# A change to a kernel

A Trainium2 kernel in raw Bass. Each change is traced through the code before it is run; then its result is given, and at the end why.

## The inputs

The reference program's inputs, by name, type and shape:

~~~text
x: float32 [4, 512, 512]
ctx_512: float32 [4, 512, 128]
L0_xattn_W_k: float32 [128, 128]
L0_xattn_b_k: float32 [128]
L0_xattn_ln_gamma: float32 [512]
L0_xattn_ln_beta: float32 [512]
L0_ffn_Wg: float32 [8, 512]
L0_ffn_W1: float32 [8, 352, 512]
L0_ffn_W2: float32 [8, 352, 512]
L0_ffn_W3: float32 [8, 512, 352]
~~~

## The kernel

This version passes the check below. Parts that the changes do not touch are left out, as marked.

~~~python
from contextlib import ExitStack
import numpy as np
import concourse.bass as bass
from concourse import mybir
ALU = mybir.AluOpType
ACT = mybir.ActivationFunctionType
F32, F16, BF16, I32, U32 = mybir.dt.float32, mybir.dt.float16, mybir.dt.bfloat16, mybir.dt.int32, mybir.dt.uint32
AX = mybir.AxisListType
P = 128
B, N, D = 4, 512, 512
C = 128
E, H = 8, 352
T = B * N
TPB = N // P
G = T // P
DC = D // P
HCH = [(0, 128), (128, 128), (256, 96)]
HC = len(HCH)
TOPK = 2
NT = (TOPK * T + E * (P - 1)) // P
NQ = NT + 1
ROW = D + 4
XEPS, SEPS = 1e-5, 1e-6
NTHR = T // P
W12N, W3N = DC * 2 * H, HC * D
WH = W12N // 2
EARLY = 2
XAHEAD = 8
FIRST = -3
W3_ORDER = (4, 5, 6, 7, 0, 1, 2, 3)
W3_LOAD_SLOT = (11, 12, 13, 14, 14, 15, 15, 16)
WARM_GATHER = 36
WARM_ROWS = 10
WARM_DRAIN = 6
WARM_SLOT = 4
WARM_LATE = 12
WARM_START = 55
PART = (0, G - TPB, G)
GROUPS = ((0, 4), (4, 4), (8, 4), (12, 2), (14, 2))
NG = len(GROUPS)
NSCALE = 2.0 ** 10
WSCALE = 2.0 ** 15
def wait(eng, sem, value):
    if isinstance(value, int) and value <= 0:
        return
    eng.wait_ge(sem, value)
def build(nc, x, xT, ctxT, wkT, bk, gamma, beta, wgT, w12, w3, out):
    ctx = ExitStack()
    with ctx:
        def sb(name, shape, dt=F32):
            return ctx.enter_context(nc.sbuf_tensor(name, shape, dt))
        def sem(name):
            return ctx.enter_context(nc.semaphore(name))
        bank = [ctx.enter_context(nc.psum_tensor(f"bank{i}", [P, 512], F32)) for i in range(8)]
        n_table = nc.dram_tensor("n_table", [T, ROW], F32, kind="Internal").ap()
# ... lines 56 to 60 left out
        xT_s = stage[:, 0:DC * N]
# ... lines 62 to 86 left out
        iota = sb("iota", [P, P])
        thr = sb("thr", [P, NTHR])
        tok1 = sb("tok1", [P, G])
# ... lines 90 to 149 left out
        qstart = sb("qstart", [P, 1])
        sel = sb("sel", [P, NQ], F16)
        tabT = sb("tabT", [P, P], F16)
        posi = sb("posi", [P, G * TOPK], I32)
        qi = sb("qi", [P, G * TOPK], I32)
        ri = sb("ri", [P, G * TOPK], I32)
        qf = sb("qf", [P, G * TOPK], F16)
        rf = sb("rf", [P, G * TOPK], F16)
        steps8 = sb("steps8", [P, P, TPB * TOPK], F16)
        tok16 = sb("tok16", [P, G, TOPK], F16)
        tfree = sb("tfree", [P, 2 * NQ])
        gidx = sb("gidx", [P, NQ], U32)
        sidx = sb("sidx", [P, NQ], U32)
        ecol = sb("ecol", [P, NQ])
        ecoli = sb("ecoli", [P, NQ], I32)
        COLS = TPB * TOPK
        oh_r = xT_s[:, 0:P * COLS].bitcast(F16).rearrange("p (a r c) -> p a r c", r=P, c=COLS)
        oh_c = xT_s[:, P * COLS:2 * P * COLS].bitcast(F16).rearrange("p (a r c) -> p a r c", r=P, c=COLS)
        cmp_t = beta_s[:, 0:NQ * E].rearrange("p (t e) -> p t e", e=E)
        zrow = prod_s
        w3junk = [Wp[:, 0:W3N].bitcast(BF16), L_s[:, :, :].rearrange("p a n -> p (a n)")[:, 0:W3N // 2].bitcast(BF16)]
        ng = [ng_s[:, k, :] for k in range(3)]
        nTm = [v[:, :].bitcast(F16) for v in (kvg_s, kv_s)]
        act_a = [L_s[:, k, 0:H] for k in range(2)]
# ... lines 174 to 204 left out
        s_dl, s_ed, s_wd, s_w1, s_w2, s_wi = [sem(n) for n in ("s_dl", "s_ed", "s_wd", "s_w1", "s_w2", "s_wi")]
        s_bn, s_mv, s_va, s_al, s_S, s_T, s_L, s_E, s_ei, s_x1 = [
            sem(n) for n in ("s_bn", "s_mv", "s_va", "s_al", "s_S", "s_T", "s_L", "s_E", "s_ei", "s_x1")]
        s_xn, s_sq, s_vd, s_vr, s_rs, s_n, s_nTp, s_nT, s_nTv, s_scp, s_top, s_ti = [
            sem(n) for n in ("s_xn", "s_sq", "s_vd", "s_vr", "s_rs", "s_n", "s_nTp", "s_nT", "s_nTv", "s_scp", "s_top", "s_ti")]
        s_r = sem("s_r")
        s_oh, s_cs, s_rank, s_cntp, s_pick, s_pos, s_rq, s_rqf, s_ohp, s_ohr, s_ohc, s_tab, s_sel, s_tabT, s_gp, s_et, s_eoff, s_esp, s_jcol = [
            sem(n) for n in ("s_oh", "s_cs", "s_rank", "s_cntp", "s_pick", "s_pos", "s_rq", "s_rqf", "s_ohp", "s_ohr", "s_ohc", "s_tab",
                             "s_sel", "s_tabT", "s_gp", "s_et", "s_eoff", "s_esp", "s_jcol")]
        s_idx, s_ohn = sem("s_idx"), sem("s_ohn")
        s_ng = [sem(f"s_ng{i}") for i in range(3)]
        s_mTp, s_mT, s_ml, s_ap, s_a, s_bp, s_h, s_hTp, s_hT, s_hl, s_yp, s_y, s_ws, s_wm = [
            sem(n) for n in ("s_mTp", "s_mT", "s_ml", "s_ap", "s_a", "s_bp", "s_h", "s_hTp", "s_hT", "s_hl", "s_yp", "s_y", "s_ws", "s_wm")]
        s_sct = sem("s_sct")
        NCONST = 21
        def hold(eng, site, *waits):
# ... lines 221 to 228 left out
        def real(b):
            return 0 <= b < B
        def row(g):
            return 0 <= g < G
        def batch_at(s, i, ahead):
            b = (s - i) // TPB + ahead
            return b if (s - i) % TPB == 0 and real(b) else None
        def by_vector(g):
            return g % 2 == 1 and g < G - TPB
        def turned_ready(eng, g):
            if by_vector(g):
                eng.wait_ge(s_nTv, sum(by_vector(i) for i in range(g + 1)))
            elif g >= 0:
                eng.wait_ge(s_nT, sum(not by_vector(i) for i in range(g + 1)))
        def score_bank(g):
            return bank[2 + g % 3] if g > G - TPB else bank[7]
        def ring_free(eng, q):
            eng.wait_ge(s_eoff, 3)
            eng.wait_ge(s_op, B)
            wait(eng, s_tab, min(q - 1, 2))
        def ybank(t):
            return bank[7] if t % 2 else bank[4]
        block = ctx.enter_context(nc.Block())
        @block.sync
        def _(eng):
# ... lines 254 to 258 left out
            def load_xT(b):
                eng.wait_ge(s_op, b)
                eng.dma_start(xT_s, xT[bass.ds(b, 1)].rearrange("a p n -> p (a n)")).then_inc(s_xT, 16)
            def load_w12(e):
                eng.dma_start(wst[e], w12[e]).then_inc(s_w[e], 16)
            for dst, src in ((ctx_s[:, 0:N], ctxT[:, 0:N]), (wk_s[:, :], wkT)):
                eng.dma_start(dst, src).then_inc(s_key, 16)
            eng.dma_start(bk_s[:, :], bk).then_inc(s_bk, 16)
            eng.dma_start(xT_s, xT[0]).then_inc(s_xT, 16)
            eng.dma_start(gam_s[:, :], gamma.to_broadcast([P, N])).then_inc(s_gam, 16)
            load_x(0)
            load_w12(0)
# ... lines 271 to 280 left out
            def slot(s):
                g = s + XAHEAD
                if TPB < g < G:
                    if g >= G - TPB:
                        eng.wait_ge(s_kvp, g - (G - TPB) + 1)
                    load_x(g)
                if s % 2 == 0 and 2 <= s // 2 + 3 < E:
                    load_w12(s // 2 + 3)
                b = batch_at(s, 0, 2)
                if b is not None:
                    load_xT(b)
                if row(s - 1):
                    g = s - 1
                    eng.wait_ge(s_x1, g + 1)
                    eng.dma_start(orows[bass.ds(g, 1)].rearrange("a p d -> (a p) d"), x_s[g]).then_inc(s_xl[g], 16)
                    eng.wait_ge(s_n, g + 1)
                    eng.dma_start(nrows[bass.ds(g, 1), :, 0:D].rearrange("a p d -> (a p) d"), n_t[g % 4]).then_inc(s_stn[g % 4], 16)
# ... lines 298 to 378 left out
            def slot(s):
                b = batch_at(s, 3, -2)
                if b is not None:
                    router_gap(b)
                if row(s + 1):
                    scale(s + 1)
                b = batch_at(s, 0, 1)
                if b is not None:
                    gamma_keys(b)
                if row(s - 2):
                    norm(s - 2)
                if s == 13:
                    eng.wait_ge(s_mp, B)
                    eng.memset(zrow[:, :], 0.0).then_inc(s_zr, 1)
                if s == 14:
                    weight_root()
# ... lines 395 to 428 left out
        def _(eng):
            eng.wait_ge(s_const, 5)
            eng.activation(spare_a[:, 0:1], half[:, :], ACT.Exp)
            def kv_evac(b):
                eng.wait_ge(s_kvp, b + 1)
                wait(eng, s_kvg, b)
                wait(eng, s_kneg, b)
                eng.activation(kv_s[:, :], bank[0][:, :], ACT.Identity, bias=bk_s[:, 0:1], accum_out=ksum[:, 0:1]).then_inc(s_kv, 1)
            def kvj_evac(b):
                eng.wait_ge(s_kvjp, b + 1)
                wait(eng, s_op, b)
                wait(eng, s_Gp, b)
                eng.activation(kvj_s[:, :, :].rearrange("p a n -> p (a n)"), bank[1][:, :], ACT.Copy).then_inc(s_kvj, 1)
            def o_evac(b):
                eng.wait_ge(s_op, b + 1)
                wait(eng, s_S, TPB * b)
                wait(eng, s_prod, b)
                eng.activation(oT_s[:, :], bank[1][:, :], ACT.Copy).then_inc(s_o, 1)
            def scaled(g):
                k = g % 2
                eng.wait_ge(s_S, g + 1)
                eng.wait_ge(s_al, g + 1)
                wait(eng, s_x1, g - 1)
                eng.activation(L_s[:, k, :], bank[2 + g % 3][:, :], ACT.Copy, scale=alpha[:, k:k + 1]).then_inc(s_T, 1)
            def turned(g):
                eng.wait_ge(s_nTp, g + 1)
                eng.wait_ge(s_scp, g + 1)
                eng.activation(nT_s[:, g % 2, :], bank[6][:, :], ACT.Copy).then_inc(s_nT, 1)
            def weigh(g):
                k = g % 2
                eng.wait_ge(s_L, g + 1)
                wait(eng, s_ei, g - 1)
                eng.activation(L_s[:, k, :], L_s[:, k, :], ACT.Exp, scale=-1.0, bias=lmin[:, k:k + 1],
                               accum_out=esum[:, k:k + 1]).then_inc(s_E, 1)
            def spread(g):
                k = g % 2
                eng.wait_ge(s_xn, g + 1)
                wait(eng, s_vd, g - 1)
                wait(eng, s_sq, g)
                eng.activation(junk[:, :], x_s[g], ACT.Square, bias=xneg[:, k:k + 1],
                               accum_out=ssq[:, k:k + 1]).then_inc(s_sq, 1)
            def slot(s):
                weight_loads(s)
                if row(s - 4) and not by_vector(s - 4):
                    turned(s - 4)
                if row(s + 1):
                    scaled(s + 1)
                if (s + 2) % 2 == 0 and 0 <= (s + 2) // 2 < E:
                    squares((s + 2) // 2)
                b = batch_at(s, 2, 2)
                if b is not None:
                    kv_evac(b)
                b = batch_at(s, 3, 2)
                if b is not None:
                    kvj_evac(b)
                if row(s - 1):
                    spread(s - 1)
                if row(s + 1):
                    weigh(s + 1)
                b = batch_at(s, 0, 1)
                if b is not None:
                    o_evac(b)
                if s in (14, 15):
                    w3_square(s - 14)
                if s == 15:
                    number(0)
                if s == 16:
                    number(1)
            def w3_square(k):
                e = W3_ORDER[k]
                eng.wait_ge(s_w3[e], 16)
                wait(eng, s_w3q, k)
                if k == 0:
                    eng.wait_ge(s_wq, E)
                if k > 1:
                    eng.wait_ge(s_x1, G)
                eng.activation(w3junk[k > 1], W3[:, e * W3N:(e + 1) * W3N], ACT.Square, accum_out=w3sq[:, e:e + 1]).then_inc(s_w3q, 1)
            def number(q):
                eng.wait_ge(s_ohp, q + 1)
                g0, m = GROUPS[q]
                a = g0 // TPB % 2
                for i in range(m):
                    cols = slice(i * TOPK, (i + 1) * TOPK)
                    eng.activation(oh_r[:, a, :, cols], oh_r[:, a, :, cols], ACT.Copy,
                                   scale=tok1[:, g0 + i:g0 + i + 1]).then_inc(s_ohn, 1)
            def router_exp(part):
                g0, g1 = PART[part], PART[part + 1]
                eng.wait_ge(s_dl, g1 // TPB)
                eng.activation(edl[:, g0:g1], dlt[:, g0:g1], ACT.Exp).then_inc(s_ed, 1)
            def squares(k):
                eng.wait_ge(s_w[k], 16)
                wait(eng, s_wq, k)
                eng.activation(wjunk, wst[k], ACT.Square, accum_out=wsq[:, k:k + 1]).then_inc(s_wq, 1)
            def w12_high(k, h):
                if k >= E:
                    return
                eng.wait_ge(s_wsc, 1)
                if k == 0:
                    eng.wait_ge(s_w3q, 2)
                wait(eng, s_lo, 2 * k - 1)
                eng.activation(Wp[:, 2 * k * W12N + h * WH:2 * k * W12N + (h + 1) * WH], wst[k][:, h * WH:(h + 1) * WH],
                               ACT.Copy, scale=wscale[:, k:k + 1]).then_inc(s_hi, 1)
            def weight_loads(n):
                for e in [e for e, at in zip(W3_ORDER, W3_LOAD_SLOT) if at == n]:
                    if e < TPB:
                        for g in range(e * W3N // D, (e + 1) * W3N // D):
                            eng.wait_ge(s_xl[g], 32)
                        eng.wait_ge(s_n, (e + 1) * W3N // D)
                    eng.dma_start(W3[:, e * W3N:(e + 1) * W3N], w3[e]).then_inc(s_w3[e], 16)
# ... lines 538 to 543 left out
            turned(G - 3)
            turned(G - 2)
            router_exp(0)
            turned(G - 1)
            w12_high(0, 0)
            w3_square(2)
            number(2)
            w12_high(0, 1)
            number(3)
            w3_square(3)
            router_exp(1)
            eng.activation(spare_a[:, 1:2], half[:, :], ACT.Silu)
            for k in range(4, E):
                w3_square(k)
            def mT_evac(t):
                if t < NT:
                    eng.wait_ge(s_mTp, t + 1)
                    wait(eng, s_bp, t - 1)
                    eng.activation(nTm[t % 2][:, 0:D], bank[5][:, :], ACT.Copy, scale=NSCALE).then_inc(s_mT, 1)
            def w3_high(t, e, c):
                if t < NT:
                    wait(eng, s_yp, t - 1)
                    eng.activation(w3p[t % 2][:, c * D:(c + 1) * D], W3[:, bass.ds(e * W3N + c * D, D)], ACT.Copy,
                                   scale=w3sc[:, bass.ds(e, 1)]).then_inc(s_w3h, 1)
            def tile(t):
                r, e = t % 2, None
                if t < NT:
                    e = eng.value_load(ecoli[0:1, t:t + 1], min_val=0, max_val=E - 1)
                    eng.wait_ge(s_ap, t + 1)
                    wait(eng, s_h, t - 1)
                    eng.activation(act_a[r], bank[r][:, 0:H], ACT.Silu, scale=winv[:, bass.ds(e, 1)]).then_inc(s_a, 1)
                if t > 0:
                    eng.wait_ge(s_hTp, t)
                    wait(eng, s_yp, t - 2)
                    eng.activation(hT[1 - r][:, 0, :], bank[6][:, 0:HC * P], ACT.Copy).then_inc(s_hT, 1)
                if t == 0:
                    mT_evac(1)
# ... lines 581 to 587 left out
                if t > 0:
                    eng.wait_ge(s_yp, t)
                    eng.wait_ge(s_wm, t)
                    wait(eng, s_sct, 16 * (t - 2))
                    eng.activation(ym[1 - r], ybank(t - 1)[:, :], ACT.Copy, scale=wm[:, 1 - r:2 - r]).then_inc(s_y, 1)
            eng.wait_ge(s_et, 1)
            eng.wait_ge(s_tab, NG)
            eng.wait_ge(s_winv, 2)
            for g in range(G - TPB, G):
                eng.wait_ge(s_xl[g], 32)
            mT_evac(0)
            w12_high(1, 0)
            w12_high(1, 1)
            eng.wait_ge(s_w3sc, 1)
            for t in range(NT + 1):
                tile(t)
        @block.vector
        def _(eng):
            def centre_keys(b):
                eng.wait_ge(s_kv, b + 1)
                eng.tensor_scalar(kneg[:, :], ksum[:, :], -1.0 / N, None, ALU.mult).then_inc(s_kneg, 1)
                eng.wait_ge(s_kneg, b + 1)
                eng.tensor_scalar(kv_s[:, :], kv_s[:, :], kneg[:, 0:1], None, ALU.add).then_inc(s_kvc, 1)
            def gram_copy(b):
                eng.wait_ge(s_Gp, b + 1)
                wait(eng, s_ogp, b)
                eng.tensor_scalar(G_s[:, :], bank[0][:, 0:C], 1.0 / N, None, ALU.mult).then_inc(s_G, 1)
            def square_in(b):
                eng.wait_ge(s_ogp, b + 1)
                eng.wait_ge(s_o, b + 1)
                wait(eng, s_mp, b)
                eng.tensor_tensor(prod_s[:, :], bank[0][:, :], oT_s[:, :], ALU.mult).then_inc(s_prod, 1)
            def mean_square(b):
                eng.wait_ge(s_mp, b + 1)
                eng.tensor_scalar(msq[:, :], bank[1][:, 0:TPB], N * SEPS * XEPS, None, ALU.add).then_inc(s_msq, 1)
            def x_stats(g):
                k = g % 2
                eng.wait_ge(s_xl[g], 16)
                eng.bn_stats(bn[:, k, :], x_s[g]).then_inc(s_bn, 1)
                hold(eng, 3, (s_bn, g + 1))
                eng.bn_aggr(mv[:, k, :], bn[:, k, :]).then_inc(s_mv, 1)
            def scale_in(g):
                b, i, k = g // TPB, g % TPB, g % 2
                eng.wait_ge(s_mv, g + 1)
                eng.wait_ge(s_msq, b + 1)
                wait(eng, s_al, g - 1)
                eng.tensor_scalar(va[:, k:k + 1], mv[:, k, 1:2], N * SEPS, msq[:, i:i + 1], ALU.mult, ALU.add).then_inc(s_va, 1)
            def classes(q):
                g0, m = GROUPS[q]
                i0 = g0 % TPB
                eng.wait_ge(s_ti, g0 + m + 1)
                eng.tensor_copy(wrow[:, g0:g0 + m, 2:4], topi[:, i0:i0 + m, 0:2]).then_inc(s_wi, 1)
                eng.wait_ge(s_wi, q + 1)
                eng.tensor_tensor(oh[:, g0:g0 + m, :, :], wrow[:, g0:g0 + m, 2:4, None].to_broadcast([P, m, TOPK, E]),
                                  iota[:, None, None, 0:E].to_broadcast([P, m, TOPK, E]), ALU.is_equal).then_inc(s_oh, 1)
            def class_sums(q):
                g0, m = GROUPS[q]
                eng.wait_ge(s_oh, q + 1)
                with nc.allow_low_precision(reason="whole numbers up to 8"):
                    eng.tensor_reduce(csum[:, q, :], oh[:, g0:g0 + m, :, :].rearrange("p g k e -> p e (g k)"), AX.X, ALU.add).then_inc(s_cs, 1)
            def places(q):
                g0, m = GROUPS[q]
                cols = slice(g0 * TOPK, (g0 + m) * TOPK)
                eng.wait_ge(s_rank, q + 1)
                wait(eng, s_pos, q)
                eng.tensor_tensor(pick[:, 0:m * TOPK, :].rearrange("p (g k) e -> p g k e", k=TOPK), oh[:, g0:g0 + m, :, :],
                                  bank[0][:, 0:m * E].rearrange("p (g e) -> p g e", e=E)[:, :, None, :].to_broadcast([P, m, TOPK, E]),
                                  ALU.mult).then_inc(s_pick, 1)
                eng.wait_ge(s_pick, q + 1)
                with nc.allow_low_precision(reason="whole numbers up to 16384"):
                    eng.tensor_reduce(posi[:, cols], pick[:, 0:m * TOPK, :], AX.X, ALU.add).then_inc(s_pos, 1)
                eng.wait_ge(s_pos, q + 1)
                eng.tensor_scalar(ri[:, cols], posi[:, cols], P - 1, None, ALU.bitwise_and).then_inc(s_rq, 1)
                eng.tensor_scalar(qi[:, cols], posi[:, cols], 7, None, ALU.arith_shift_right).then_inc(s_rq, 1)
                eng.wait_ge(s_rq, 2 * q + 1)
                eng.tensor_copy(rf[:, cols], ri[:, cols]).then_inc(s_rqf, 1)
                eng.wait_ge(s_rq, 2 * q + 2)
                eng.tensor_copy(qf[:, cols], qi[:, cols]).then_inc(s_rqf, 1)
            def columns(q):
                g0, m = GROUPS[q]
                i0, a = g0 % TPB * TOPK, g0 // TPB % 2
                ring_free(eng, q)
                cols, ring = slice(g0 * TOPK, (g0 + m) * TOPK), slice(i0, i0 + m * TOPK)
                shape = [P, P, m * TOPK]
                eng.wait_ge(s_rqf, 2 * q + 1)
                eng.tensor_tensor(oh_r[:, a, :, ring], steps8[:, :, ring], rf[:, None, cols].to_broadcast(shape), ALU.is_equal).then_inc(s_ohp, 1)
                eng.wait_ge(s_rqf, 2 * q + 2)
                eng.tensor_tensor(oh_c[:, a, :, ring], steps8[:, :, ring], qf[:, None, cols].to_broadcast(shape), ALU.is_equal).then_inc(s_ohc, 1)
                if q == NG - 1:
                    eng.wait_ge(s_ohp, q + 1)
                    eng.tensor_tensor(oh_r[:, a, :, ring], oh_r[:, a, :, ring],
                                      tok16[:, g0:g0 + m, :].rearrange("p g k -> p (g k)")[:, None, :].to_broadcast(shape), ALU.mult).then_inc(s_ohr, 1)
            def weight_sums():
                eng.wait_ge(s_wqp, 1)
                eng.tensor_tensor(wsum[:, :], bank[1][:, 0:E], guard[:, :], ALU.max).then_inc(s_wmax, 1)
            def weight_scale():
                eng.wait_ge(s_wrs, 1)
                eng.tensor_scalar(wscale[:, :], wrs[:, :], WSCALE, None, ALU.mult).then_inc(s_wsc, 1)
                eng.tensor_scalar(winvh[:, :], wrs[:, :], 2.0 ** 7 / (WSCALE * NSCALE), None, ALU.mult).then_inc(s_winv, 1)
                eng.reciprocal(wrec[:, :], wrs[:, :]).then_inc(s_wrec, 1)
                eng.wait_ge(s_wrec, 1)
                eng.tensor_scalar(winv[:, :], wrec[:, :], 1.0 / (WSCALE * NSCALE), None, ALU.mult).then_inc(s_winv, 1)
            def w12_low(k, h):
                if k >= E:
                    return
                eng.wait_ge(s_hi, 2 * k + h + 1)
                wait(eng, s_lo, 2 * k)
                cols = slice(h * WH, (h + 1) * WH)
                high = Wp[:, 2 * k * W12N:(2 * k + 1) * W12N]
                low = Wp[:, (2 * k + 1) * W12N:(2 * k + 2) * W12N]
                eng.scalar_tensor_tensor(low[:, cols], wst[k][:, cols], wscale[:, k:k + 1], high[:, cols],
                                         ALU.mult, ALU.subtract).then_inc(s_lo, 1)
            def least(g):
                k = g % 2
                hold(eng, 4, (s_T, g + 1), (s_E, g - 1))
                eng.tensor_tensor_reduce(L_s[:, k, :], L_s[:, k, :], beta_s[:, :], 1.0, 3.0e38, ALU.add, ALU.min,
                                         lmin[:, k:k + 1]).then_inc(s_L, 1)
            def residual(g):
# ... lines 706 to 713 left out
                eng.wait_ge(s_x1, g + 1)
                eng.tensor_scalar(xneg[:, k:k + 1], xsum[:, k:k + 1], -1.0 / D, None, ALU.mult).then_inc(s_xn, 1)
            def chosen(g):
                b, i = g // TPB, g % TPB
                eng.wait_ge(s_scp, g + 3)
                wait(eng, s_dl, b - 1)
                eng.max(top[:, g % (2 * TPB), :], score_bank(g)[:, 0:E]).then_inc(s_top, 1)
                eng.wait_ge(s_top, g + 1)
                eng.max_index(topi[:, i, :], top[:, g % (2 * TPB), :], score_bank(g)[:, 0:E]).then_inc(s_ti, 1)
            def turned(g):
                eng.wait_ge(s_nTp, g + 1)
                eng.wait_ge(s_scp, g + 1)
                eng.tensor_copy(nT_s[:, g % 2, :], bank[6][:, :]).then_inc(s_nTv, 1)
            def slot(s):
                if row(s):
                    scale_in(s)
                if row(s - 5) and by_vector(s - 5):
                    turned(s - 5)
                b = batch_at(s, 3, 1)
                if b is not None:
                    square_in(b)
                if row(s - 2):
                    residual(s - 2)
                if row(s + 2):
                    x_stats(s + 2)
                b = batch_at(s, 0, 1)
                if b is not None:
                    centre_keys(b)
                b = batch_at(s, 2, 1)
                if b:
                    gram_copy(b)
                if row(s - 6):
                    chosen(s - 6)
                if s == 14:
                    weight_sums()
                b = batch_at(s, 1, -2)
                if b is not None:
                    classes(b)
                    class_sums(b)
                if row(s):
                    least(s)
                if s == 12:
                    places(0)
                if s == 14:
                    columns(0)
                if s == 15:
                    places(1)
                if s == 16:
                    weight_scale()
                    columns(1)
                b = batch_at(s, 3, 1)
                if b is not None:
                    mean_square(b)
            eng.memset(spare_v[:, 12:13], 0.0).then_inc(s_scp, 1)
            eng.memset(spare_v[:, 13:14], 0.0).then_inc(s_scp, 1)
            eng.memset(spare_v[:, 15:16], 0.0).then_inc(s_ti, 1)
            eng.wait_ge(s_const, NCONST)
            eng.tensor_copy(steps8[:, :, :], iota[:, :, None].to_broadcast([P, P, TPB * TOPK])).then_inc(s_eoff, 1)
            eng.tensor_copy(tok16[:, :, :], tok1[:, :, None].to_broadcast([P, G, TOPK])).then_inc(s_eoff, 1)
            eng.tensor_copy(eoff[:, :, :], ecode[:, None, :].to_broadcast([P, TPB, E])).then_inc(s_eoff, 1)
            eng.tensor_tensor(espread[:, :], epart[:, :], ecode[:, :], ALU.subtract).then_inc(s_esp, 1)
            eng.wait_ge(s_esp, 1)
            eng.tensor_tensor_reduce(espread[:, :], espread[:, :], emask[:, :], 1.0, 0.0, ALU.mult, ALU.add, jcol[:, :]).then_inc(s_jcol, 1)
            centre_keys(0)
            eng.wait_ge(s_gam, 16)
            eng.tensor_scalar(gam_s[:, :], gam_s[:, :], -1.0, None, ALU.mult).then_inc(s_ngam, 1)
            gram_copy(0)
            eng.wait_ge(s_beta, 16)
            eng.tensor_scalar(beta_s[:, :], beta_s[:, :], -1.0, None, ALU.mult).then_inc(s_ngam, 1)
            for s in range(FIRST + 1, G + 2):
                slot(s)
            chosen(G - 4)
            chosen(G - 3)
            classes(3)
            class_sums(3)
            places(2)
            chosen(G - 2)
            columns(2)
            chosen(G - 1)
            classes(4)
            class_sums(4)
            places(3)
            columns(3)
            steps = [0]
            def then(ins):
                steps[0] += 1
                ins.then_inc(s_r, 1)
                eng.wait_ge(s_r, steps[0])
            places(NG - 1)
            columns(NG - 1)
            eng.wait_ge(s_cntp, 1)
            then(eng.tensor_tensor(cmp_n[:, :, :], bank[1][:, 0:E, None].to_broadcast([P, E, NTHR]),
                                   thr[:, None, :].to_broadcast([P, E, NTHR]), ALU.is_gt))
# ... lines 807 to 809 left out
            then(eng.tensor_tensor(start[:, :], tend[:, :], ntile[:, :], ALU.subtract))
            eng.wait_ge(s_jcol, 1)
            then(eng.tensor_tensor_reduce(espread[:, :], start[:, :], emask[:, :], 1.0, 0.0, ALU.mult, ALU.add, qstart[:, :]))
            eng.tensor_scalar(sel[:, :], iota[:, 0:NQ], jcol[:, 0:1], qstart[:, 0:1], ALU.subtract, ALU.is_equal).then_inc(s_sel, 1)
            eng.wait_ge(s_tab, NG)
            eng.tensor_copy(tabT[:, :], bank[5][:, 0:P]).then_inc(s_tabT, 1)
            eng.wait_ge(s_gp, 1)
            eng.tensor_scalar(gidx[:, :], bank[6][:, 0:NQ], -1.0, 0.0, ALU.add, ALU.max).then_inc(s_idx, 1)
            then(eng.tensor_scalar(tfree[:, 0:NQ], bank[6][:, 0:NQ], 0.0, dump1[:, 0:1], ALU.is_equal, ALU.mult))
            eng.scalar_tensor_tensor(sidx[:, :], bank[6][:, 0:NQ], -1.0, tfree[:, 0:NQ], ALU.add, ALU.add).then_inc(s_idx, 1)
            then(eng.tensor_tensor(cmp_t, iota[:, 0:NQ, None].to_broadcast([P, NQ, E]),
                                   tend[:, None, :].to_broadcast([P, NQ, E]), ALU.is_ge))
# ... lines 822 to 824 left out
            def w3_sums():
                eng.wait_ge(s_w3qp, 1)
                eng.tensor_tensor(w3sum[:, :], bank[4][:, 0:E], guard[:, :], ALU.max).then_inc(s_w3s, 1)
            def w3_scale():
                eng.wait_ge(s_w3r, 1)
                eng.tensor_scalar(w3sc[:, :], w3rs[:, :], WSCALE, None, ALU.mult).then_inc(s_w3sc, 1)
                eng.reciprocal(w3rec[:, :], w3rs[:, :]).then_inc(s_w3rec, 1)
                eng.wait_ge(s_winv, 2)
                eng.scalar_tensor_tensor(yinv[:, :], winv[:, :], 2.0 ** 28, winv[:, :], ALU.mult, ALU.mult).then_inc(s_yt, 1)
                eng.wait_ge(s_yt, 1)
                eng.wait_ge(s_w3rec, 1)
                eng.tensor_tensor(yinv[:, :], yinv[:, :], w3rec[:, :], ALU.mult).then_inc(s_yinv, 1)
# ... lines 837 to 841 left out
            def low_rows(t):
                if t < NT:
                    eng.wait_ge(s_mT, t + 1)
                    eng.scalar_tensor_tensor(nTm[t % 2][:, D:2 * D], bank[5][:, :], NSCALE, nTm[t % 2][:, 0:D], ALU.mult,
                                             ALU.subtract).then_inc(s_ml, 1)
            def tile(t):
                r = t % 2
                if t < NT:
# ... lines 850 to 852 left out
                    eng.tensor_scalar(wsel[:, :], ng[t % 3][:, D + 2:D + 4], ecol[:, t:t + 1], yinv[:, bass.ds(e, 1)],
                                      ALU.is_equal, ALU.mult).then_inc(s_ws, 1)
                    eng.wait_ge(s_ws, t + 1)
                    wait(eng, s_y, t - 1)
# ... lines 857 to 861 left out
                if t < NT:
# ... lines 863 to 867 left out
                    wait(eng, s_hTp, t - 1)
                    eng.scalar_tensor_tensor(hid[r], bank[2 + r][:, 0:H], winvh[:, bass.ds(e, 1)], act_a[r], ALU.mult, ALU.mult).then_inc(s_h, 1)
                    w12_low(t + EARLY, 0)
                    if t > 0:
                        low_rows(t + 1)
                    w3_low(t, e, 1)
                    w3_low(t, e, 2)
                    w12_low(t + EARLY, 1)
            eng.wait_ge(s_et, 1)
            w12_low(0, 0)
            low_rows(0)
            w12_low(0, 1)
            w3_sums()
            w12_low(1, 0)
            w3_scale()
            w12_low(1, 1)
            eng.wait_ge(s_yinv, 1)
            for t in range(NT + 1):
                tile(t)
        @block.tensor
        def _(eng):
            tabled = []
            wide = steps8[:, :, :].rearrange("p a c -> p (a c)")[:, 0:3 * P]
            def warm(moving, times, home=5):
                for _ in range(times):
                    eng.matmul(bank[home][:, P:P + moving.shape[-1]], ones16[:, :], moving, start=home != 5 or not tabled, stop=True,
                               skip_group_check=True)
            def rank(q):
                g0, m = GROUPS[q]
                eng.wait_ge(s_eoff, 3)
                eng.wait_ge(s_oh, q + 1)
                wait(eng, s_cs, q)
                eng.wait_ge(s_prod, B)
                wait(eng, s_pick, q)
                eng.matmul(bank[0][:, 0:m * E], ones16[:, :], eoff[:, 0:m, :].rearrange("p a e -> p (a e)"), start=True, stop=False)
                for a in range(m):
                    for earlier in range(q):
                        eng.matmul(bank[0][:, a * E:(a + 1) * E], ones16[:, :], csum[:, earlier, :], start=False, stop=False,
                                   skip_group_check=True)
                    for k in range(TOPK):
                        if a > 0:
                            eng.matmul(bank[0][:, a * E:m * E], ones16[:, :], oh[:, g0:g0 + m - a, k, :], start=False, stop=False,
                                       skip_group_check=True)
                for k in range(TOPK):
                    mm = eng.matmul(bank[0][:, 0:m * E], below[:, :], oh[:, g0:g0 + m, k, :], start=False, stop=(k == TOPK - 1))
                mm.then_inc(s_rank, 1)
            def counts():
                eng.wait_ge(s_wmax, 1)
                eng.wait_ge(s_cs, NG)
                for q in range(NG):
                    mm = eng.matmul(bank[1][:, 0:E], ones16[:, :], csum[:, q, :], start=(q == 0), stop=(q == NG - 1))
                mm.then_inc(s_cntp, 1)
            def table(q):
                g0, m = GROUPS[q]
                i0, a = g0 % TPB * TOPK, g0 // TPB % 2
                eng.wait_ge(s_ohc, q + 1)
                if q < NG - 1:
                    eng.wait_ge(s_ohn, g0 + m)
                else:
                    eng.wait_ge(s_ohr, 1)
                for c in range(m * TOPK):
                    mm = eng.matmul(bank[5][:, 0:P], oh_c[:, a, :, i0 + c], oh_r[:, a, :, i0 + c], start=(q == 0 and c == 0),
                                    stop=(q == NG - 1 and c == m * TOPK - 1), skip_group_check=True)
                tabled.append(q)
                mm.then_inc(s_tab, 1)
            def keys(b):
                wait(eng, s_prod, b)
                eng.matmul(bank[0][:, :], wk_s[:, :], ctx_s[:, bass.ds(b * N, N)], start=True, stop=True).then_inc(s_kvp, 1)
            def turn_keys(b):
                eng.wait_ge(s_kvc, b + 1)
                wait(eng, s_msq, b)
                for c in range(TPB):
                    mm = eng.transpose(bank[1][:, c * C:(c + 1) * C], kv_s[:, c * P:(c + 1) * P], ident[:, :])
                mm.then_inc(s_kvjp, 1)
            def gram(b):
                eng.wait_ge(s_kvj, b + 1)
                eng.wait_ge(s_kv, b + 1)
                for c in range(TPB):
                    mm = eng.matmul(bank[0][:, 0:C], kvj_s[:, c, :], kvj_s[:, c, :], start=(c == 0), stop=(c == TPB - 1))
                mm.then_inc(s_Gp, 1)
            def outs(b):
                eng.wait_ge(s_xT, 16 * (b + 1))
                eng.wait_ge(s_kvj, b + 1)
                for c in range(DC):
                    mm = eng.matmul(bank[1][:, :], kvj_s[:, c, :], xT_s[:, c * N:(c + 1) * N], start=(c == 0), stop=(c == DC - 1))
                mm.then_inc(s_op, 1)
            def gram_outs(b):
                eng.wait_ge(s_G, b + 1)
                eng.wait_ge(s_o, b + 1)
                eng.matmul(bank[0][:, :], G_s[:, :], oT_s[:, :], start=True, stop=True).then_inc(s_ogp, 1)
            def squares(b):
                eng.wait_ge(s_prod, b + 1)
                for i in range(TPB):
                    mm = eng.matmul(bank[1][:, i:i + 1], prod_s[:, i * P:(i + 1) * P], ones[:, 0:1], start=True, stop=True)
                mm.then_inc(s_mp, 1)
            def sims(g):
                b, i = g // TPB, g % TPB
                eng.wait_ge(s_o, b + 1)
                eng.wait_ge(s_kvg, b + 1)
                wait(eng, s_T, g - 2)
                eng.matmul(bank[2 + g % 3][:, :], oT_s[:, i * P:(i + 1) * P], kvg_s[:, :], start=True, stop=True).then_inc(s_S, 1)
            def turn_n(g):
                eng.wait_ge(s_n, g + 1)
                turned_ready(eng, g - 1)
                for c in range(DC):
                    mm = eng.transpose(bank[6][:, c * P:(c + 1) * P], n_t[g % 4][:, c * P:(c + 1) * P], ident[:, :])
                mm.then_inc(s_nTp, 1)
            def weight_norms():
                eng.wait_ge(s_msq, B)
                eng.wait_ge(s_wq, E)
                eng.matmul(bank[1][:, 0:E], ones[:, :], wsq[:, :], start=True, stop=True).then_inc(s_wqp, 1)
            def router(g):
                turned_ready(eng, g)
                if score_bank(g) is bank[7]:
                    eng.wait_ge(s_ti, g + 1)
                else:
                    eng.wait_ge(s_T, G)
                for c in range(DC):
                    mm = eng.matmul(score_bank(g)[:, 0:E], nT_s[:, g % 2, c * P:(c + 1) * P], wg_s[:, c, :], start=(c == 0), stop=(c == DC - 1))
                mm.then_inc(s_scp, 1)
            def slot(s):
                b = batch_at(s, 1, 1)
                if b:
                    gram(b)
                b = batch_at(s, 0, 1)
                if b is not None:
                    turn_keys(b)
                b = batch_at(s, 2, 2)
                if b is not None:
                    if b == 1:
                        squares(0)
                        eng.wait_ge(s_ctx1, 16)
                    if b == 2:
                        eng.wait_ge(s_cin, 16 * 2)
                    keys(b)
                if row(s - 5):
                    if s == 5:
                        eng.wait_ge(s_cin, 16 * 2)
                    router(s - 5)
                if s < 11:
                    warm(ones16[:, :], WARM_SLOT)
                else:
                    warm(wide, WARM_LATE)
                if s == 11:
                    rank(0)
                if s == 14:
                    rank(1)
                b = batch_at(s, 2, 1)
                if b:
                    squares(b)
                b = batch_at(s, 1, 1)
                if b is not None:
                    gram_outs(b)
                if row(s + 3):
                    sims(s + 3)
                b = batch_at(s, 0, 1)
                if b is not None:
                    outs(b)
                if row(s - 3):
                    turn_n(s - 3)
                if s == 13:
                    weight_norms()
            eng.wait_ge(s_const, 1)
            warm(ones16[:, :], WARM_START)
            eng.wait_ge(s_const, NCONST)
            eng.wait_ge(s_key, 16 * 2)
            keys(0)
            warm(ones16[:, :], 4 * WARM_SLOT)
            turn_keys(0)
# ... lines 1037 to 1039 left out
            for s in range(FIRST, G):
                slot(s)
            router(G - 5)
            warm(wide, WARM_DRAIN)
            turn_n(G - 3)
            router(G - 4)
            table(0)
            turn_n(G - 2)
            router(G - 3)
            rank(2)
            turn_n(G - 1)
            router(G - 2)
            rank(3)
            router(G - 1)
            table(1)
            rank(4)
            counts()
            table(2)
            table(3)
            warm(wide, WARM_DRAIN // 2)
            table(4)
            eng.wait_ge(s_sel, 1)
            eng.wait_ge(s_tabT, 1)
            eng.matmul(bank[6][:, 0:NQ], tabT[:, :], sel[:, :], start=True, stop=True).then_inc(s_gp, 1)
            warm(oh[:, :, :, :].rearrange("p g k e -> p (g k e)"), WARM_GATHER, 7)
            def turn_rows(t):
                if t < NT:
                    eng.wait_ge(s_ng[t % 3], 16 * (t // 3 + 1))
                    wait(eng, s_ml, t)
                    for c in range(DC):
                        mm = eng.transpose(bank[5][:, c * P:(c + 1) * P], ng[t % 3][:, c * P:(c + 1) * P], ident[:, :])
                    mm.then_inc(s_mTp, 1)
            def up(e, which, r):
                for c in range(DC):
# ... lines 1074 to 1120 left out
def kernel(x, ctx_512, L0_xattn_W_k, L0_xattn_b_k, L0_xattn_ln_gamma, L0_xattn_ln_beta, L0_ffn_Wg, L0_ffn_W1, L0_ffn_W2, L0_ffn_W3):
    import concourse.bacc as bacc
    from concourse.bass_utils import run_bass_kernel_spmd
    def chunks(a):
        return np.ascontiguousarray(a.reshape(-1, P, a.shape[-1]).transpose(1, 0, 2))
# ... lines 1126 to 1142 left out
    aps = [nc.dram_tensor(f"in_{k}", v.shape, F32, kind="ExternalInput").ap() for k, v in arrays.items()]
    out = nc.dram_tensor("out_0", [T + P, D], F32, kind="ExternalOutput").ap()
# ... lines 1145 to 1148 left out
~~~

## The check

Each version is built for the chip and then run in the instruction-level simulator with its race detector on. The run must end, and the outputs must be finite and agree with the reference within bounds. A version can fail by a data race, a semaphore race, a deadlock, NaN or inf, wrong values, a read of memory that it has not written, or a refusal by the build. The simulator fills memory that was never written with NaN and refuses most reads of bytes that still belong to an earlier tile.

## Change 1, to the kernel above

~~~diff
--- before.py
+++ after.py
@@ -33,7 +33,8 @@
 WARM_ROWS = 10
 WARM_DRAIN = 6
 WARM_SLOT = 4
-WARM_LATE = 12
+WARM_LATE = 8
+WARM_LAST = 12
 WARM_START = 55
 PART = (0, G - TPB, G)
 GROUPS = ((0, 4), (4, 4), (8, 4), (12, 2), (14, 2))
@@ -153,18 +154,17 @@
         posi = sb("posi", [P, G * TOPK], I32)
         qi = sb("qi", [P, G * TOPK], I32)
         ri = sb("ri", [P, G * TOPK], I32)
-        qf = sb("qf", [P, G * TOPK], F16)
-        rf = sb("rf", [P, G * TOPK], F16)
-        steps8 = sb("steps8", [P, P, TPB * TOPK], F16)
-        tok16 = sb("tok16", [P, G, TOPK], F16)
+        qf = sb("qf", [P, G * TOPK])
+        rf = sb("rf", [P, G * TOPK])
+        ramp = sb("ramp", [P, 3, P], F16)
         tfree = sb("tfree", [P, 2 * NQ])
         gidx = sb("gidx", [P, NQ], U32)
         sidx = sb("sidx", [P, NQ], U32)
         ecol = sb("ecol", [P, NQ])
         ecoli = sb("ecoli", [P, NQ], I32)
         COLS = TPB * TOPK
-        oh_r = xT_s[:, 0:P * COLS].bitcast(F16).rearrange("p (a r c) -> p a r c", r=P, c=COLS)
-        oh_c = xT_s[:, P * COLS:2 * P * COLS].bitcast(F16).rearrange("p (a r c) -> p a r c", r=P, c=COLS)
+        oh_r = xT_s[:, 0:P * COLS].bitcast(F16).rearrange("p (a c r) -> p a c r", c=COLS, r=P)
+        oh_c = xT_s[:, P * COLS:2 * P * COLS].bitcast(F16).rearrange("p (a c r) -> p a c r", c=COLS, r=P)
         cmp_t = beta_s[:, 0:NQ * E].rearrange("p (t e) -> p t e", e=E)
         zrow = prod_s
         w3junk = [Wp[:, 0:W3N].bitcast(BF16), L_s[:, :, :].rearrange("p a n -> p (a n)")[:, 0:W3N // 2].bitcast(BF16)]
@@ -208,10 +208,10 @@
         s_xn, s_sq, s_vd, s_vr, s_rs, s_n, s_nTp, s_nT, s_nTv, s_scp, s_top, s_ti = [
             sem(n) for n in ("s_xn", "s_sq", "s_vd", "s_vr", "s_rs", "s_n", "s_nTp", "s_nT", "s_nTv", "s_scp", "s_top", "s_ti")]
         s_r = sem("s_r")
-        s_oh, s_cs, s_rank, s_cntp, s_pick, s_pos, s_rq, s_rqf, s_ohp, s_ohr, s_ohc, s_tab, s_sel, s_tabT, s_gp, s_et, s_eoff, s_esp, s_jcol = [
-            sem(n) for n in ("s_oh", "s_cs", "s_rank", "s_cntp", "s_pick", "s_pos", "s_rq", "s_rqf", "s_ohp", "s_ohr", "s_ohc", "s_tab",
+        s_oh, s_cs, s_rank, s_cntp, s_pick, s_pos, s_rq, s_rqf, s_ohr, s_ohc, s_tab, s_sel, s_tabT, s_gp, s_et, s_eoff, s_esp, s_jcol = [
+            sem(n) for n in ("s_oh", "s_cs", "s_rank", "s_cntp", "s_pick", "s_pos", "s_rq", "s_rqf", "s_ohr", "s_ohc", "s_tab",
                              "s_sel", "s_tabT", "s_gp", "s_et", "s_eoff", "s_esp", "s_jcol")]
-        s_idx, s_ohn = sem("s_idx"), sem("s_ohn")
+        s_idx = sem("s_idx")
         s_ng = [sem(f"s_ng{i}") for i in range(3)]
         s_mTp, s_mT, s_ml, s_ap, s_a, s_bp, s_h, s_hTp, s_hT, s_hl, s_yp, s_y, s_ws, s_wm = [
             sem(n) for n in ("s_mTp", "s_mT", "s_ml", "s_ap", "s_a", "s_bp", "s_h", "s_hTp", "s_hT", "s_hl", "s_yp", "s_y", "s_ws", "s_wm")]
@@ -243,7 +243,7 @@
         def score_bank(g):
             return bank[2 + g % 3] if g > G - TPB else bank[7]
         def ring_free(eng, q):
-            eng.wait_ge(s_eoff, 3)
+            eng.wait_ge(s_eoff, 2)
             eng.wait_ge(s_op, B)
             wait(eng, s_tab, min(q - 1, 2))
         def ybank(t):
@@ -469,31 +469,27 @@
                                accum_out=ssq[:, k:k + 1]).then_inc(s_sq, 1)
             def slot(s):
                 weight_loads(s)
+                if row(s + 1):
+                    scaled(s + 1)
                 if row(s - 4) and not by_vector(s - 4):
                     turned(s - 4)
-                if row(s + 1):
-                    scaled(s + 1)
                 if (s + 2) % 2 == 0 and 0 <= (s + 2) // 2 < E:
                     squares((s + 2) // 2)
                 b = batch_at(s, 2, 2)
                 if b is not None:
                     kv_evac(b)
-                b = batch_at(s, 3, 2)
-                if b is not None:
-                    kvj_evac(b)
                 if row(s - 1):
                     spread(s - 1)
                 if row(s + 1):
                     weigh(s + 1)
+                b = batch_at(s, 3, 2)
+                if b is not None:
+                    kvj_evac(b)
                 b = batch_at(s, 0, 1)
                 if b is not None:
                     o_evac(b)
                 if s in (14, 15):
                     w3_square(s - 14)
-                if s == 15:
-                    number(0)
-                if s == 16:
-                    number(1)
             def w3_square(k):
                 e = W3_ORDER[k]
                 eng.wait_ge(s_w3[e], 16)
@@ -503,14 +499,6 @@
                 if k > 1:
                     eng.wait_ge(s_x1, G)
                 eng.activation(w3junk[k > 1], W3[:, e * W3N:(e + 1) * W3N], ACT.Square, accum_out=w3sq[:, e:e + 1]).then_inc(s_w3q, 1)
-            def number(q):
-                eng.wait_ge(s_ohp, q + 1)
-                g0, m = GROUPS[q]
-                a = g0 // TPB % 2
-                for i in range(m):
-                    cols = slice(i * TOPK, (i + 1) * TOPK)
-                    eng.activation(oh_r[:, a, :, cols], oh_r[:, a, :, cols], ACT.Copy,
-                                   scale=tok1[:, g0 + i:g0 + i + 1]).then_inc(s_ohn, 1)
             def router_exp(part):
                 g0, g1 = PART[part], PART[part + 1]
                 eng.wait_ge(s_dl, g1 // TPB)
@@ -547,9 +535,7 @@
             turned(G - 1)
             w12_high(0, 0)
             w3_square(2)
-            number(2)
             w12_high(0, 1)
-            number(3)
             w3_square(3)
             router_exp(1)
             eng.activation(spare_a[:, 1:2], half[:, :], ACT.Silu)
@@ -595,8 +581,8 @@
             eng.wait_ge(s_winv, 2)
             for g in range(G - TPB, G):
                 eng.wait_ge(s_xl[g], 32)
+            w12_high(1, 0)
             mT_evac(0)
-            w12_high(1, 0)
             w12_high(1, 1)
             eng.wait_ge(s_w3sc, 1)
             for t in range(NT + 1):
@@ -667,16 +653,12 @@
                 g0, m = GROUPS[q]
                 i0, a = g0 % TPB * TOPK, g0 // TPB % 2
                 ring_free(eng, q)
-                cols, ring = slice(g0 * TOPK, (g0 + m) * TOPK), slice(i0, i0 + m * TOPK)
-                shape = [P, P, m * TOPK]
-                eng.wait_ge(s_rqf, 2 * q + 1)
-                eng.tensor_tensor(oh_r[:, a, :, ring], steps8[:, :, ring], rf[:, None, cols].to_broadcast(shape), ALU.is_equal).then_inc(s_ohp, 1)
                 eng.wait_ge(s_rqf, 2 * q + 2)
-                eng.tensor_tensor(oh_c[:, a, :, ring], steps8[:, :, ring], qf[:, None, cols].to_broadcast(shape), ALU.is_equal).then_inc(s_ohc, 1)
-                if q == NG - 1:
-                    eng.wait_ge(s_ohp, q + 1)
-                    eng.tensor_tensor(oh_r[:, a, :, ring], oh_r[:, a, :, ring],
-                                      tok16[:, g0:g0 + m, :].rearrange("p g k -> p (g k)")[:, None, :].to_broadcast(shape), ALU.mult).then_inc(s_ohr, 1)
+                for c in range(m * TOPK):
+                    n, g = g0 * TOPK + c, g0 + c // TOPK
+                    eng.tensor_scalar(oh_r[:, a, i0 + c, :], ramp[:, 0, :], rf[:, n:n + 1], tok1[:, g:g + 1],
+                                      ALU.is_equal, ALU.mult).then_inc(s_ohr, 1)
+                    eng.tensor_scalar(oh_c[:, a, i0 + c, :], ramp[:, 0, :], qf[:, n:n + 1], None, ALU.is_equal).then_inc(s_ohc, 1)
             def weight_sums():
                 eng.wait_ge(s_wqp, 1)
                 eng.tensor_tensor(wsum[:, :], bank[1][:, 0:E], guard[:, :], ALU.max).then_inc(s_wmax, 1)
@@ -727,18 +709,16 @@
             def slot(s):
                 if row(s):
                     scale_in(s)
-                if row(s - 5) and by_vector(s - 5):
-                    turned(s - 5)
                 b = batch_at(s, 3, 1)
                 if b is not None:
                     square_in(b)
                 if row(s - 2):
                     residual(s - 2)
+                b = batch_at(s, 0, 1)
+                if b is not None:
+                    centre_keys(b)
                 if row(s + 2):
                     x_stats(s + 2)
-                b = batch_at(s, 0, 1)
-                if b is not None:
-                    centre_keys(b)
                 b = batch_at(s, 2, 1)
                 if b:
                     gram_copy(b)
@@ -750,6 +730,8 @@
                 if b is not None:
                     classes(b)
                     class_sums(b)
+                if row(s - 5) and by_vector(s - 5):
+                    turned(s - 5)
                 if row(s):
                     least(s)
                 if s == 12:
@@ -768,8 +750,7 @@
             eng.memset(spare_v[:, 13:14], 0.0).then_inc(s_scp, 1)
             eng.memset(spare_v[:, 15:16], 0.0).then_inc(s_ti, 1)
             eng.wait_ge(s_const, NCONST)
-            eng.tensor_copy(steps8[:, :, :], iota[:, :, None].to_broadcast([P, P, TPB * TOPK])).then_inc(s_eoff, 1)
-            eng.tensor_copy(tok16[:, :, :], tok1[:, :, None].to_broadcast([P, G, TOPK])).then_inc(s_eoff, 1)
+            eng.tensor_copy(ramp[:, :, :], iota[:, None, :].to_broadcast([P, 3, P])).then_inc(s_eoff, 1)
             eng.tensor_copy(eoff[:, :, :], ecode[:, None, :].to_broadcast([P, TPB, E])).then_inc(s_eoff, 1)
             eng.tensor_tensor(espread[:, :], epart[:, :], ecode[:, :], ALU.subtract).then_inc(s_esp, 1)
             eng.wait_ge(s_esp, 1)
@@ -783,16 +764,16 @@
             for s in range(FIRST + 1, G + 2):
                 slot(s)
             chosen(G - 4)
+            places(2)
             chosen(G - 3)
             classes(3)
             class_sums(3)
-            places(2)
+            columns(2)
             chosen(G - 2)
-            columns(2)
+            places(3)
             chosen(G - 1)
             classes(4)
             class_sums(4)
-            places(3)
             columns(3)
             steps = [0]
             def then(ins):
@@ -875,8 +856,8 @@
                     w12_low(t + EARLY, 1)
             eng.wait_ge(s_et, 1)
             w12_low(0, 0)
+            w12_low(0, 1)
             low_rows(0)
-            w12_low(0, 1)
             w3_sums()
             w12_low(1, 0)
             w3_scale()
@@ -887,14 +868,14 @@
         @block.tensor
         def _(eng):
             tabled = []
-            wide = steps8[:, :, :].rearrange("p a c -> p (a c)")[:, 0:3 * P]
+            wide = ramp[:, :, :].rearrange("p a c -> p (a c)")
             def warm(moving, times, home=5):
                 for _ in range(times):
                     eng.matmul(bank[home][:, P:P + moving.shape[-1]], ones16[:, :], moving, start=home != 5 or not tabled, stop=True,
                                skip_group_check=True)
             def rank(q):
                 g0, m = GROUPS[q]
-                eng.wait_ge(s_eoff, 3)
+                eng.wait_ge(s_eoff, 2)
                 eng.wait_ge(s_oh, q + 1)
                 wait(eng, s_cs, q)
                 eng.wait_ge(s_prod, B)
@@ -920,13 +901,10 @@
             def table(q):
                 g0, m = GROUPS[q]
                 i0, a = g0 % TPB * TOPK, g0 // TPB % 2
-                eng.wait_ge(s_ohc, q + 1)
-                if q < NG - 1:
-                    eng.wait_ge(s_ohn, g0 + m)
-                else:
-                    eng.wait_ge(s_ohr, 1)
                 for c in range(m * TOPK):
-                    mm = eng.matmul(bank[5][:, 0:P], oh_c[:, a, :, i0 + c], oh_r[:, a, :, i0 + c], start=(q == 0 and c == 0),
+                    eng.wait_ge(s_ohr, g0 * TOPK + c + 1)
+                    eng.wait_ge(s_ohc, g0 * TOPK + c + 1)
+                    mm = eng.matmul(bank[5][:, 0:P], oh_c[:, a, i0 + c, :], oh_r[:, a, i0 + c, :], start=(q == 0 and c == 0),
                                     stop=(q == NG - 1 and c == m * TOPK - 1), skip_group_check=True)
                 tabled.append(q)
                 mm.then_inc(s_tab, 1)
@@ -989,9 +967,6 @@
                 b = batch_at(s, 1, 1)
                 if b:
                     gram(b)
-                b = batch_at(s, 0, 1)
-                if b is not None:
-                    turn_keys(b)
                 b = batch_at(s, 2, 2)
                 if b is not None:
                     if b == 1:
@@ -1007,7 +982,7 @@
                 if s < 11:
                     warm(ones16[:, :], WARM_SLOT)
                 else:
-                    warm(wide, WARM_LATE)
+                    warm(wide, WARM_LATE if s < 14 else WARM_LAST)
                 if s == 11:
                     rank(0)
                 if s == 14:
@@ -1015,18 +990,22 @@
                 b = batch_at(s, 2, 1)
                 if b:
                     squares(b)
-                b = batch_at(s, 1, 1)
-                if b is not None:
-                    gram_outs(b)
                 if row(s + 3):
                     sims(s + 3)
                 b = batch_at(s, 0, 1)
                 if b is not None:
-                    outs(b)
+                    turn_keys(b)
                 if row(s - 3):
                     turn_n(s - 3)
+                if b is not None:
+                    outs(b)
+                b = batch_at(s, 1, 1)
+                if b is not None:
+                    gram_outs(b)
                 if s == 13:
                     weight_norms()
+                if s == 15:
+                    table(0)
             eng.wait_ge(s_const, 1)
             warm(ones16[:, :], WARM_START)
             eng.wait_ge(s_const, NCONST)
@@ -1043,18 +1022,18 @@
             warm(wide, WARM_DRAIN)
             turn_n(G - 3)
             router(G - 4)
-            table(0)
+            warm(wide, WARM_DRAIN)
             turn_n(G - 2)
+            rank(2)
             router(G - 3)
-            rank(2)
             turn_n(G - 1)
             router(G - 2)
+            table(1)
             rank(3)
             router(G - 1)
-            table(1)
+            table(2)
             rank(4)
             counts()
-            table(2)
             table(3)
             warm(wide, WARM_DRAIN // 2)
             table(4)
~~~

### Trace

1. Diff in order.
 - Constants: WARM_LATE 12 to 8, new WARM_LAST 12.
 - qf, rf become F32. steps8 and tok16 go; ramp [P,3,P] F16 comes. oh_r, oh_c change from (a r c) to (a c r) inside xT_s.
 - s_ohp and s_ohn go. ring_free waits s_eoff 2, not 3.
 - Scalar slot: scaled before turned; kvj_evac after weigh. number() and its calls go. w12_high(1,0) moves before mT_evac(0).
 - columns: per-column tensor_scalar pairs incrementing s_ohr, s_ohc.
 - Vector slot: centre_keys before x_stats; turned moves to just before least. The ramp copy replaces two copies. The tail is reordered; w12_low(0,1) precedes low_rows(0).
 - Tensor: wide views ramp; rank waits s_eoff 2; table waits per column. turn_keys, outs and gram_outs move later, sims moves ahead; table(0) enters slot 15; the tail is reordered.

2. Shapes and space. oh_r takes 1024 F32 columns = 2048 F16 = 2*8*128, which matches a, c, r. `oh_c[:, a, i0 + c, :]` is [128,128]. wide is 3*128 = 384 wide, and P+384 = 512, exactly one bank. steps8 (2048 B) and tok16 (64 B) leave; ramp (768 B) and 128 B for qf and rf arrive, so space shrinks.

3. Operands. `tensor_scalar(oh_r..., ramp[:, 0, :], rf[:, n:n+1], tok1[:, g:g+1], is_equal, mult)` has one SBUF tensor and two [P,1] scalars. The Trainium skill's VectorE page requires two pointer scalars to share a dtype: rf is now F32 and tok1 is F32. Token numbers plus one reach 2048, exact in F16. This replaces both number() and the tok16 multiply: every group, the last included, gets its factor once. n = g0*2+c and g = g0+c//2 match the old column order.

4. Is ramp written before it is read? Columns wait s_eoff 2, and the two copies, ramp and eoff, give exactly 2. rank's wait of 2 also covers eoff. warm(wide) in slot 11 precedes rank(0)'s wait. Tensor has by then passed turn_keys, `wait_ge(s_kvc, b + 1)`, signalled by a Vector instruction behind the ramp copy in a strict FIFO. It closes there.

5. Counts. columns(0), (1), (2) each issue 8 pairs, columns(3) and (4) issue 4. table(3) waits 12*2+1 = 25 to 28, after 24 from the first three; table(4) waits 29 to 32. Total 32. All increments of one semaphore come from Vector in order. s_rqf 2q+2 covers rf and qf: before columns(2), places(0..2) give 6; before columns(3), 8.

6. Ring reuse. Group 2 reuses a=0: ring_free waits s_tab 1, table(0). Group 3 uses a=1, columns 0..3, and group 4 columns 4..7; both wait s_tab 2, table(1). outs(3), the last reader of xT_s, is covered by s_op 4.

7. Bank 5. table(0) in slot 15 starts the group. `tabled.append(q)` makes later home-5 warms use start=False, including both WARM_DRAIN bursts. Does a warm clear the table's bits? No: no start follows in bank 5 until the table is read, and warms touch columns 128..511 only. No warm follows table(0) within slot 15.

8. Removed waits: table's s_ohn and s_ohp waits go with number(); no printed line still waits on them.

9. Tensor/Scalar cycle around keys, batch b. turn_keys(b) is in tensor slot 4b-4; kvj_evac(b) in scalar slot 4b-5, now after weigh(4b-4). For b=1: scalar slot -1 does scaled(0), weigh(0), then kvj_evac(1). weigh(0) needs least(0) in vector slot 0, behind centre_keys(1), which needs kv_evac(1) of scalar slot -2: done. Tensor slot 0: sims(3) needs s_T 1, scaled(0): done before kvj_evac. Then turn_keys(1) needs s_kvc 2 and s_msq 1, mean_square(0) at vector slot -1. Then outs(1), which waits s_kvj 2. No cycle.

10. Middle trip b=2: tensor slot 4 does sims(7) (s_T 5, scaled(4), scalar slot 3), turn_keys(2), turn_n(1). turn_n(1) needs turned(0), scalar slot 4, now behind scaled(5), which needs scale_in(5) in vector slot 5, so vector slot 4 entire. That slot needs least(4) (s_T 5) and centre_keys(2), with nothing after turn_keys in tensor slot 4. kvj_evac(2) in scalar slot 3 needs turn_keys(2), which is ahead of turn_n(1). Putting turn_n first would have locked; it is not first.
 o_evac(2), scalar slot 4, needs weigh(5), hence least(5): vector slot 5 wants scaled(5) and work of earlier slots. sims(8) in tensor slot 5 then finds s_o 3. o_evac overwrites oT_s only after s_S 8, sims(7), which precedes outs.

11. gram_outs(2) is now behind sims(8) and turn_n(2) in tensor slot 5. turn_n(2) needs turned(1), vector slot 6, behind gram_copy(2) and chosen(0). These want gram(2) and router(0), both at the front of tensor slot 5. square_in(2) comes in vector slot 7. router(1) in slot 6 also needs turned(1), and keys(3) ahead of it needs square_in(2), which turned(1) precedes. Last trip, b=3: slots 8 and 9, same offsets. Bank 1 still passes turn_keys, kvj_evac, outs, o_evac, squares under s_kvj, s_op and s_prod; bank 0 takes gram_outs under s_G, then keys under s_prod.

12. Slot 15: table(0) needs columns(0), vector slot 14, where weight_sums needs weight_norms (tensor slot 13), and least(14) needs scaled(14) (scalar slot 13). Closed.

13. Tail. Tensor: turn_n(14), rank(2), router(13), turn_n(15), router(14), table(1), rank(3), router(15), table(2), rank(4), counts, table(3). rank(2) needs classes(2), vector slot 17, on chosen(11), router(11): earlier. places(2) needs rank(2). classes(3) needs s_ti 15, chosen(13), router(13): ahead of rank(3). chosen(14) needs router(14), ahead of rank(3); places(3) needs rank(3). chosen(15) needs router(15). table(2) wants columns(2), issued before chosen(14). rank(4) wants classes(4) and s_pick 4, places(3). columns(3) wants table(1). Scalar's turned(15) wants s_scp 16, router(13), ahead of turn_n(15). No cycle.

14. Scalar w12_high(1,0) before mT_evac(0): it waits s_lo 1, from w12_low(0,0), which needs only s_et and s_hi 1. low_rows(0) needs mT_evac(0), now behind that; w12_low(0,1) needs s_hi 2, issued earlier. No lock. Could the move lose an order that mT_evac(0) gave through s_mTp? The Wp layout and the gather are left out. Waits on s_et, s_tab NG, s_winv and s_xl for rows 12 to 15 stand ahead of it, and turned(15) carries s_n 16. The printed lines show no conflict. w12_high(1,1) has the same s_lo wait as before, so low_rows(0) added no order there.

15. Forecast. No fault was found. The riskiest new access is the rewriting of the oh_r and oh_c rings column by column, closed by `wait(eng, s_tab, min(q - 1, 2))` and the per-column s_ohr and s_ohc waits. The riskiest order is kvj_evac against turn_keys, closed by turn_keys standing ahead of turn_n. Left-out layout lines are the remaining doubt. The version is expected to pass.

Verdict before the run: it passes the check (chance of passing: 86 in 100).

### Result

The version deadlocked.

~~~text
DeadlockException: Deadlock detected!
simulate(): machine quiescent with 14 timeline(s) still parked — deadlock:
  Core 0: DVE waits for PE, PE waits for DVE.
  Core 0: DVE is stuck at I-3654 (TensorTensor, kernel.py:664): s_wqp (Sem142) is 0 and must be >= 1. PE I-6583 (Matmult, kernel.py:956) would add 1, but comes 5 instructions after I-6577, where PE is stuck.
  Core 0: PE is stuck at I-6577 (Matmult, kernel.py:951): s_nTv (Sem207) is 4 and must be >= 5. DVE I-3657 (TensorCopy, kernel.py:708) would add 1, but comes 2 instructions after I-3654, where DVE is stuck; 1 more instruction would add to it.
  Core 0: PL is stuck at I-381 (EventSemaphore, just before kernel.py:343): s_va (Sem191) is 15 and must be >= 16. DVE I-3683 (TensorScalarPtr, kernel.py:620) would add 1, but comes 24 instructions after I-3654, where DVE is stuck.
  Core 0: SP is stuck at I-146 (DMACopy, kernel.py:297): s_n (Sem204) is 12 and must be >= 13. PL I-393 (TensorScalarPtr, kernel.py:354) would add 1, but comes 7 instructions after I-381, where PL is stuck; 3 more instructions would add to
~~~

## Trying a fix

The Vector engine is parked in `weight_sums()` of slot 14, with `s_wqp` 0 of 1. `weight_norms()` adds it in Tensor slot 13, behind `turn_n(10)`. There Tensor is parked: `turned_ready(9)` counts rows 1, 3, 5, 7, 9 and wants `s_nTv` 5, but it is 4. The fifth comes from Vector's `turned(9)`, in slot 14 also. The change moved the `turned(s - 5)` call from the slot's front to below `weight_sums()`, which closed the cycle. `s_va` 15 (missing `scale_in(15)`) and `s_n` 12 follow from it; the message is cut there. A repair must issue `turned(9)` before that wait. Putting `weight_sums()` below `turned` keeps the new late place of the copy. Classes run in odd slots, where `s - 5` is even, so they never precede a Vector turn.

~~~diff
--- before.py
+++ after.py
@@ -725,6 +725,4 @@
                 if row(s - 6):
                     chosen(s - 6)
-                if s == 14:
-                    weight_sums()
                 b = batch_at(s, 1, -2)
                 if b is not None:
@@ -733,4 +731,6 @@
                 if row(s - 5) and by_vector(s - 5):
                     turned(s - 5)
+                if s == 14:
+                    weight_sums()
                 if row(s):
                     least(s)
~~~

`turned(9)` needs only `turn_n(9)` and old routers, so Tensor passes `turn_n(10)` and reaches `weight_norms()`. No count or space changes. The Pool's `scale(15)` already needs `scale_in(15)` of Vector slot 15, so the later `weight_sums()` blocks nothing before `weight_root()`. Slots 14 to 16 and the tail close when traced again, `table(0)` after `turn_n(12)` included. What remains is a race hidden by the deadlock, such as the earlier `w12_high(1, 0)` against left-out layout. Chance of passing: 86 in 100.

The patched version passed the check.

The run confirms the cure in the simulator; it was not run on a chip. The patch reorders two Vector calls and drops no wait. `weight_sums()` gives up its place ahead of `turned(9)`; the rest of change 1 stays. "A repair must issue `turned(9)` before that wait" is too strong: by the printed waits, calling `weight_norms()` ahead of `turn_n(10)` in Tensor's slot 13 would break the cycle too, but no run tried it. The try's statement about the Pool's `scale(15)` and `weight_root()` rests partly on left-out lines. "What remains is a race" was a doubt about left-out layout; the check of the patched version reported no race.

## Why change 1 failed

A wait must not stand before the increment that its own signaller needs. The rule comes from the code and the message.

The kernel before the change also has `turn_n(10)` ahead of `weight_norms()` in Tensor's slot 13, but its Vector `turned` comes right after `scale_in`, ahead of `weight_sums()`.

A chip run, not run, would hang too: the Trainium skill's PSUM page makes VectorE's queue strict FIFO and has TensorE's matmuls start in program order, and its debugging page lists unsatisfiable waits as a cause of hangs.

The trace in hindsight. Step 12 went wrong. It wrote "`weight_sums` needs `weight_norms` (tensor slot 13)" and closed the case without walking Tensor's slot 13 up to that last call, as if an earlier slot number on Tensor meant no dependence on Vector's slot 14.

Step 11 ran Vector's moved `turned` for row 1 and then wrote "same offsets" for the last trip, slots 8 and 9. That does not reach slots 13 and 14, where the one-off `s == 13` and `s == 14` calls break the periodicity. Step 1 did record that `turned` moved to just before `least`, but step 12 did not use it.

Step 8 gave `table` a wait on `s_ohp` that it never had: the old `s_ohp` waits were in `number` and, for the last group, in `columns`. All of them are removed, so this slip did not cause the deadlock.

Step 15's conclusion that no fault was found is therefore false, and its choice of `kvj_evac` against `turn_keys` as the riskiest order missed the decisive one. Steps 4, 5 and 6, on `ramp`, the counts and the rings, met no objection when the patched version passed.

To carry over. When a call is moved later within a software-pipelined slot, list every wait it now stands behind, one-off `if s == ...` calls included. For each, walk the signalling engine's queue up to the increment and check that nothing there waits on the moved call, directly or through another engine.
